# A change to a kernel

A Trainium2 kernel in raw Bass. Each change is traced through the code before it is run; then its result is given, and at the end why.

## The inputs

From the reference program:

~~~python
kernel_name = 'mk_adaln_d1_jaxref_r4_5ee368'
~~~

The reference program's inputs, by name, type and shape:

~~~text
L0_attn_x: float32 [4, 512, 512]
L0_attn_wq: float32 [512, 3072]
L0_attn_wkv_a: float32 [512, 192]
L0_attn_wkv_b: float32 [128, 4096]
L0_attn_wo: float32 [2048, 512]
L0_ffn_wa: float32 [512, 16]
L0_ffn_rg: float32 [16, 512, 256]
L0_ffn_rgb: float32 [16, 256]
L0_ffn_rw1: float32 [16, 512, 256]
L0_ffn_rb1: float32 [16, 256]
L0_ffn_rw2: float32 [16, 256, 512]
L0_ffn_rb2: float32 [16, 512]
L0_ffn_sg: float32 [2, 512, 256]
L0_ffn_sgb: float32 [2, 256]
L0_ffn_sw1: float32 [2, 512, 256]
L0_ffn_sb1: float32 [2, 256]
L0_ffn_sw2: float32 [2, 256, 512]
L0_ffn_sb2: float32 [2, 512]
L0_c: float32 [4, 512]
L0_wmod: float32 [512, 3072]
~~~

## The kernel

This version passes the check below. Parts that the changes do not touch are left out, as marked.

~~~python
from contextlib import ExitStack
import numpy as np
import concourse.bass as bass
from concourse import mybir
ALU = mybir.AluOpType
ACT = mybir.ActivationFunctionType
AX = mybir.AxisListType
F32 = mybir.dt.float32
F32R = mybir.dt.float32r
BF16 = mybir.dt.bfloat16
I32 = mybir.dt.int32
U32 = mybir.dt.uint32
B, S, D = 4, 512, 512
H, NOPE, ROPE, VD, LORA = 16, 128, 64, 128, 128
E, SH, F = 16, 2, 256
P = 128
DC = D // P
FC = F // P
TB = S // P
# ... lines 20 to 27 left out
NBLK = (B * S * TOP - E) // PB + E
NE = E + SH
VECS = 6
class Chain:
    def __init__(self, eng, sem, base=0):
        self.eng, self.sem, self.base, self.n = eng, sem, base, 0
# ... lines 34 to 36 left out
    def wait(self):
        self.n += 1
        self.eng.wait_ge(self.sem, self.base + self.n)
class Kernel:
    def __init__(self, nc, ctx, ins, out):
        self.nc, self.ctx, self.out = nc, ctx, out
        self.ins = ins
        self.sems = []
        d = lambda name, shape, dt: nc.dram_tensor(name, shape, dt, kind="Internal").ap()
        self.mod_d = d("mod_d", [B, VECS * D], F32)
        self.wqk_d = d("wqk_d", [H, P, 2, DC, P], F32)
        self.hT_d = d("hT_d", [B, P, DC, 2, S], F32)
        self.cT_d = d("cT_d", [B, P, 2, S], F32)
        self.kpe_d = d("kpe_d", [B, P, 2, S], F32)
        self.c_d = d("c_d", [B, P, TB, 2, P], F32)
        self.qpe_d = d("qpe_d", [B, H * HALF // P, P, P // HALF, S], F32)
        self.mhl_d = d("mhl_d", [H // 2, P, 2, 2, D], F32)
        self.w1s_d = d("w1s_d", [NE, P, DC, 2, 2 * F], F32)
        self.w2s_d = d("w2s_d", [NE, P, FC, 2, D], F32)
        self.base_d = d("base_d", [B, TB, P, D], F32)
        self.sum_d = d("sum_d", [B, TB, P, D], F32)
        self.h2_d = d("h2_d", [B * S, D], F32)
        self.xs_d = d("xs_d", [NBLK * PB, D], F32)
        self.y_d = d("y_d", [NBLK * PB, D], F32)
        self.ident = self.sb("ident", [P, P], F32)
    def sb(self, name, shape, dt, ctx=None):
        return (ctx or self.ctx).enter_context(self.nc.sbuf_tensor(name, shape, dt))
    def ps(self, name, shape, dt, ctx):
        return ctx.enter_context(self.nc.psum_tensor(name, shape, dt))
    def sem(self, name):
        self.sems.append(self.nc.alloc_semaphore(name=name))
        return self.sems[-1]
# ... lines 69 to 80 left out
class Front:
    def __init__(self, K, ctx):
        sb = lambda n, s, d: K.sb(n, s, d, ctx)
        self.x0 = sb("f_x0", [P, TB, D], F32)
        self.mask = sb("f_mask", [P, S], BF16)
        self.st = sb("f_st", [P, TB, 6], F32)
        self.mv = sb("f_mv", [P, TB, 2], F32)
        self.ve = sb("f_ve", [P, TB], F32)
        self.rs = sb("f_rs", [P, TB], F32)
        self.half = sb("f_half", [P, TB], F32)
        self.x_in, self.t_in = [K.sem("p_x_in0"), K.sem("p_x_in1")], K.sem("p_t_in")
        self.pch, self.dch, self.step_v = K.sem("p_pch"), K.sem("p_dch"), K.sem("p_step_v")
        self.var_ok, self.rstd_ok, self.x_n = K.sem("p_var_ok"), K.sem("p_rstd_ok"), K.sem("p_x_n")
    def stats(self, nc, dve, b, x, seen):
# ... lines 95 to 99 left out
        dve.wait_ge(ch.sem, ch.base + ch.n)
# ... lines 101 to 104 left out
        dve.wait_ge(ch.sem, ch.base + ch.n)
# ... lines 106 to 108 left out
        for t in range(TB):
            m = nc.vector.tensor_scalar(x[:, t], x[:, t], self.mv[:, t, 0:1], self.rs[:, t:t + 1], ALU.subtract, ALU.mult)
        m.then_inc(self.x_n, 1)
    def rstd(self, nc, pool, b):
# ... lines 113 to 120 stand in the diff
        self.wqk = K.sb("a_wqk", [P, 2, 2, DC, P], F32R, ctx)
        self.qpe = K.sb("a_qpe", [P, 2, S], F32R, ctx)
        self.rw = K.sb("a_rw", [P, 2, 2 * F + D // 2], F32, ctx)
        self.w_in, self.q_in = [K.sem("a_w_in0"), K.sem("a_w_in1")], [K.sem("a_q_in0"), K.sem("a_q_in1")]
        self.raw_in = [K.sem("a_raw_in0"), K.sem("a_raw_in1")]
        self.out_h, self.out_q = [K.sem("p_out_h0"), K.sem("p_out_h1")], [K.sem("p_out_q0"), K.sem("p_out_q1")]
        self.out_k, self.out_c = K.sem("p_out_k"), K.sem("p_out_c")
        self.out_s = [K.sem("w_out0"), K.sem("w_out1")]
        self.K = K
    def load_w(self, sp, g, u):
        sp.dma_start(self.wqk[:, u].rearrange("p s c n -> p (s c n)").bitcast(F32),
                     self.K.wqk_d[bass.ds(g % H, 1)].rearrange("a p s c n -> p (a s c n)")).then_inc(self.w_in[u], 16)
    def load_q(self, sp, g, u):
        sp.dma_start(self.qpe[:, u].bitcast(F32), self.K.qpe_d.rearrange("b g (h r) k n -> (b g h) (r k) n", r=HALF)[bass.ds(g, 1)]
                     .rearrange("a p n -> p (a n)")).then_inc(self.q_in[u], 16)
    def raw(self, sp, b, e, q, shared):
        g_, w_, d_ = ("sg", "sw1", "sw2") if shared else ("rg", "rw1", "rw2")
        one = bass.ds(e, 1)
        row = slice(q * P, (q + 1) * P)
        f_, o = slice(q // 2 * P, (q // 2 + 1) * P), q % 2 * (D // 2)
        ins = self.K.ins
        for n, src in enumerate((ins["L0_ffn_" + g_][one, row, :], ins["L0_ffn_" + w_][one, row, :],
                                 ins["L0_ffn_" + d_][one, f_, o:o + D // 2])):
            sp.dma_start(self.rw[:, b, n * F:(n + 1) * F], src.rearrange("a p f -> (a p) f")).then_inc(self.raw_in[b], 16)
    def stored(self, eng):
        for u in range(2):
            eng.wait_ge(self.out_h[u], 16 * (B // 2 + 1 - u))
            eng.wait_ge(self.out_q[u], 16 * (B * TB // 2 + 1))
            eng.wait_ge(self.out_s[u], 32 * (H // 2))
        eng.wait_ge(self.out_k, 16 * (P // HALF + 1) * B)
        eng.wait_ge(self.out_c, 16 * B)
class Weights:
    def __init__(self, K, ctx):
        sb = lambda n, s, d: K.sb(n, s, d, ctx)
        self.spare = sb("w_spare", [P, DC, 2, S], F32)
        self.hl = sb("w_hl", [P, 2, 2, D], F32R)
        self.ml = sb("w_ml", [P, 2, 2, D], F32R)
        self.wq = sb("w_wq", [P, 2, DC, P], F32)
        self.wo = sb("w_wo", [P, 2, D], F32)
        self.wkv = sb("w_wkv", [P, 2, KVD], F32)
        self.wqT = sb("w_wqT", [P, D], F32)
        self.kvT = sb("w_kvT", [P, KVD], F32)
        self.wm = sb("w_wm", [P, 2, DC, D], F32)
        self.mrow = sb("w_mrow", [B, 2, D], F32)
        self.msgn = sb("w_msgn", [B, D], F32)
        self.csT = sb("w_csT", [P, DC, B], F32)
def stage_front(K, N, X, A, W, modcol):
# ... lines 168 to 173 left out
    FEW = B - 1
# ... lines 175 to 180 left out
    with ExitStack() as ctx:
        sb = lambda n, s, d: K.sb(n, s, d, ctx)
        wpe = sb("p_wpe", [P, DC, 2, NG, 2, P], F32R)
        wc = sb("p_wc", [P, DC, 2, 2 * P], F32R)
        mc = sb("p_mc", [P, 2, 2, DC], F32)
        hT = [sb("p_hT", [P, DC, 2, S], F32R), A.hT[:, 0]]
        ck_ = sb("p_ck", [P, 2, 2, S], F32R)
        cr_ = sb("p_cr", [P, TB, 2, P], F32R)
        qs = sb("p_qs", [P, 2, 4, S], F32R)
# ... lines 190 to 195 left out
        tab = N.rows
        cs, csg = N.t[0:B, 0], N.t[0:B, 1]
        maskf = N.acc[:, 3, 0:P]
        ck = lambda b, n: A.cT[:, 0] if b == FEW and n == 0 else ck_[:, n]
        cr = lambda b: cr_ if b < FEW else A.cv
        wcst = N.h[:, :, :].rearrange("p a n -> p (a n)")[:, 0:DC * NC].rearrange("p (c n) -> p c n", c=DC)
        wst = qs[:, :, :, :].bitcast(F32).rearrange("p a b n -> p (a b n)").rearrange("p (c n) -> p c n", c=DC)
        px = K.ps("p_px", [P, 2, S], F32, ctx)
        pc = K.ps("p_pc", [P, 2, S], F32, ctx)
        pq = K.ps("p_pq", [P, 2, 2, S], F32, ctx)
        pw, pm = pq[:, 1, 0], pq[:, 1, 1]
        pr = pc[0:B, 1]
        w_in, wc_in, t_in, w_hi, w_lo = (K.sem("p_w_in"), K.sem("p_wc_in"), X.t_in, K.sem("p_w_hi"), K.sem("p_w_lo"))
        x_n, x_t, mc_ok = X.x_n, K.sem("p_x_t"), K.sem("p_mc_ok")
# ... lines 210 to 214 left out
        out_h, out_q, out_k, out_c = A.out_h, A.out_q, A.out_k, A.out_c
# ... lines 216 to 222 left out
        in_s, out_s = [K.sem("w_in0"), K.sem("w_in1")], A.out_s
        tr, ev, mm, s_hi, s_lo = K.sem("w_tr"), K.sem("w_ev"), K.sem("w_mm"), K.sem("w_hi"), K.sem("w_lo")
        def sync(sp):
            def load_x(b):
                sp.dma_start(xs[b % 2][:, :, :], K.ins["L0_attn_x"][batch(b)].rearrange("(t p) n -> p t n", p=P)).then_inc(X.x_in[b % 2], 16)
            def load(h):
                u = h % 2
                sp.dma_start(W.wq[:, u], K.ins["L0_attn_wq"].rearrange("(c p) n -> p c n", p=P)[
                    :, :, h * QD:h * QD + NOPE]).then_inc(in_s[u], 16)
                sp.dma_start(W.wkv[:, u], K.ins["L0_attn_wkv_b"][:, h * KVD:(h + 1) * KVD]).then_inc(in_s[u], 16)
                sp.dma_start(W.wo[:, u], K.ins["L0_attn_wo"][h * VD:(h + 1) * VD, :]).then_inc(in_s[u], 16)
            def load_mod(v):
                sp.dma_start(W.wm[:, v % 2], K.ins["L0_wmod"].rearrange("(c p) (v n) -> v p c n", p=P, n=D)[v]
                             ).then_inc(wm_in[v % 2], 16)
            def head(h):
# ... lines 238 to 242 left out
                sp.dma_start(K.wqk_d[h:h + 1].rearrange("a p s c n -> p (a s) (c n)"),
                             W.hl[:, u].bitcast(F32)).then_inc(out_s[u], 16)
                sp.dma_start(K.mhl_d[h // 2, :, u], W.ml[:, u].bitcast(F32)).then_inc(out_s[u], 16)
            def store_h(b):
                sp.wait_ge(h_hi, b * DC + DC)
                sp.wait_ge(h_lo, b * DC + DC)
                sp.dma_start(K.hT_d[batch(b)].rearrange("p c s n -> p (c s n)"),
                             hT[b % 2].rearrange("p c s n -> p (c s n)").bitcast(F32)).then_inc(out_h[b % 2], 16)
# ... lines 251 to 266 left out
            def store_mod(v):
                sp.wait_ge(mod_ok, v - 1)
                sp.dma_start(K.mod_d[:, v * D:(v + 1) * D], W.mrow[:, v % 2]).then_inc(mod_out[v % 2], 16)
            sp.dma_start(K.ident[:, :], K.ins["c_const"][0]).then_inc(const_in, 16)
# ... lines 271 to 282 left out
            sp.dma_start(N.rows[:, :, :], K.ins["c_rope"].rearrange("a p n -> p a n")).then_inc(t_in, 16)
# ... lines 284 to 287 left out
            for b in range(FEW):
                if b + 2 < B:
                    sp.wait_ge(x_t, b * DC + DC)
# ... lines 291 to 327 left out
        def gpsimd(pool):
# ... lines 329 to 339 left out
            nc.gpsimd.memset(X.mask[:, 0:S - P], 0.0).then_inc(mask_z, 1)
            pool.wait_ge(mask_in, 16)
            nc.gpsimd.tensor_copy(X.mask[:, S - P:S], maskf).then_inc(mask_z, 1)
# ... lines 343 to 350 left out
        def scalar(act):
            def h_high(b, c):
                v = b % 2
                act.wait_ge(x_t, b * DC + c + 1)
# ... lines 355 to 363 left out
            def take(h):
                act.wait_ge(tr, h + 1)
                nc.scalar.activation(W.wqT[:, :], pw, ACT.Copy).then_inc(ev, 1)
                nc.scalar.activation(W.kvT[:, :], pm[:, 0:KVD], ACT.Copy).then_inc(ev, 1)
            def high(h):
# ... lines 369 to 372 left out
                nc.scalar.activation(W.hl[:, u, 0], pw, ACT.Copy).then_inc(s_hi, 1)
                nc.scalar.activation(W.ml[:, u, 0], pm, ACT.Copy).then_inc(s_hi, 1)
# ... lines 375 to 437 left out
        def vector(dve):
# ... lines 439 to 446 left out
            def h_whole_low(b, c):
# ... lines 448 to 452 left out
                nc.vector.tensor_tensor(hT[v][:, c, 1], hf[:, c % 2], hT[v][:, c, 0].bitcast(F32), ALU.subtract).then_inc(h_lo, 1)
            def low(h):
                u = h % 2
                dve.wait_ge(s_hi, 2 * h + 1)
                nc.vector.tensor_tensor(W.hl[:, u, 1], pw, W.hl[:, u, 0].bitcast(F32), ALU.subtract).then_inc(s_lo, 1)
                dve.wait_ge(s_hi, 2 * h + 2)
                nc.vector.tensor_tensor(W.ml[:, u, 1], pm, W.ml[:, u, 0].bitcast(F32), ALU.subtract).then_inc(s_lo, 1)
# ... lines 460 to 494 left out
            def rotate(b, g):
                dve.wait_ge(qp, b * NG + g + 1)
                dve.wait_ge(rot, b * NG + g + 1)
                src = pq[:, g % 2 if b == FEW else 0]
# ... lines 499 to 507 left out
            nc.vector.tensor_copy(W.csT[:, :, :], pw[:, 0:DC * B].rearrange("p (c b) -> p c b", b=B)).then_inc(cs_ok, 1)
# ... lines 509 to 511 left out
            nc.vector.tensor_copy(W.mrow[:, 0], pw[0:B]).then_inc(row_ok, 1)
# ... lines 513 to 521 left out
            nc.vector.tensor_scalar(W.mrow[:, 1], pm[0:B], 1.0, None, ALU.add).then_inc(row_ok, 1)
# ... lines 523 to 561 left out
        def tensor(pe):
            def x_trans(b, c):
                if b or c >= 2:
                    pe.wait_ge(h_full, b * DC + c - 1)
                for t in range(TB):
                    m = nc.tensor.transpose(px[:, c % 2, t * P:(t + 1) * P], xs[b % 2][:, t, c * P:(c + 1) * P], K.ident[:, :])
                m.then_inc(x_t, 1)
            def product(out, b, w):
                h = hT[b % 2]
# ... lines 571 to 577 left out
            def turned(b):
                pe.wait_ge(c_lo, b + 1)
                for t in range(TB):
                    m = nc.tensor.transpose(pc[:, 0, t * P:(t + 1) * P], cf[:, t * P:(t + 1) * P], K.ident[:, :])
                m.then_inc(ct, 1)
            def transposes(h):
# ... lines 584 to 587 left out
                for c in range(DC):
                    nc.tensor.transpose(pw[:, c * P:(c + 1) * P], W.wq[:, u, c], K.ident[:, :])
                for n in range(2):
                    t = nc.tensor.transpose(pm[:, n * P:(n + 1) * P], W.wkv[:, u, n * P:(n + 1) * P], K.ident[:, :])
                t.then_inc(tr, 1)
            def products(h):
                pe.wait_ge(ev, 2 * h + 2)
                for c in range(DC):
                    nc.tensor.matmul(pw[:, c * P:(c + 1) * P], W.wqT[:, c * P:(c + 1) * P], W.kvT[:, 0:P], start=True, stop=True)
                nc.tensor.matmul(pm, W.kvT[:, P:2 * P], W.wo[:, h % 2], start=True, stop=True).then_inc(mm, 1)
            def mod(b, v):
# ... lines 599 to 602 left out
                for c in range(DC):
                    m = nc.tensor.matmul(pr, W.csT[:, c], W.wm[:, v % 2, c], start=c == 0, stop=c == DC - 1)
# ... lines 605 to 610 left out
            for c in range(DC):
                t = nc.tensor.transpose(pw[:, c * B:(c + 1) * B], csg[:, c * P:(c + 1) * P], K.ident[0:B, 0:B])
            t.then_inc(cs_t, 1)
            pe.wait_ge(cs_ok, 1)
            for v, row in enumerate((pw, pm)):
                pe.wait_ge(wm_in[v], 16)
                for c in range(DC):
                    m = nc.tensor.matmul(row[0:B], W.csT[:, c], W.wm[:, v, c], start=c == 0, stop=c == DC - 1)
# ... lines 619 to 624 left out
            for v in range(2):
                for c in range(DC):
                    o = (v * DC + c) * B
                    t = nc.tensor.transpose(pc[:, 0, o:o + B], W.mrow[:, v, c * P:(c + 1) * P], K.ident[0:B, 0:B])
# ... lines 629 to 670 left out
class SecondNorm:
    def __init__(self, K, ctx):
        self.K = K
        sb = lambda n, s, d: K.sb(n, s, d, ctx)
        self.acc = sb("n_acc", [P, TB, D], F32)
        self.x = sb("n_x", [P, TB, D], F32)
        self.t = sb("n_t", [P, TB, D], F32)
        self.h = sb("n_h", [P, TB, D], F32)
        self.rows = sb("n_rows", [P, 4, D], F32)
        self.b2 = sb("n_b2", [P, D], F32)
        self.st = sb("n_st", [P, TB, 6], F32)
        self.mv = sb("n_mv", [P, TB, 2], F32)
        self.ve = sb("n_ve", [P, TB], F32)
        self.rs = sb("n_rs", [P, TB], F32)
        self.half = sb("n_half", [P, TB], F32)
# ... lines 686 to 690 left out
    def prepare(self, pool):
# ... lines 692 to 696 left out
        for e in range(SH):
            pool.dma_start(self.t[:, e], ins[e:e + 1, :].broadcast_to([P, D])).then_inc(self.loaded, 16)
        pool.wait_ge(self.loaded, 16 * SH)
        self.chain.after(nc.gpsimd.tensor_tensor(self.b2[:, :], self.t[:, 0], self.t[:, 1], ALU.add))
    def load(self, pool, b):
        K = self.K
# ... lines 703 to 709 stand in the diff
        size = 1 if freed is None else TB
        def tiles(out, a, b_, op, sem):
            for i in range(0, TB, size):
                ins = tt(out[:, i:i + size], a[:, i:i + size], b_(i), op)
                if sem is ch.sem:
                    ins.then_inc(sem, 1)
                    ch.n += 1
            if sem is ch.sem:
                pool.wait_ge(ch.sem, ch.base + ch.n)
            else:
                ins.then_inc(sem, 1)
        row = lambda v: lambda i: self.rows[:, v:v + 1].broadcast_to([P, size, D])
        tile_of = lambda src: lambda i: src[:, i:i + size]
        tiles(t, self.acc, row(0), ALU.mult, ch.sem)
        if freed is None:
            nc.gpsimd.memset(self.acc[:, :, :], 0.0).then_inc(self.acc_used, 1)
        else:
            pool.sem_inc(freed, 1)
# ... lines 728 to 733 stand in the diff
            ch.n += 1
        pool.wait_ge(ch.sem, ch.base + ch.n)
        tiles(h, h, row(2), ALU.mult, ch.sem)
        tiles(h, h, row(1), ALU.add, ch.sem)
        if ready is None:
            pool.dma_start(K.h2_d[b * S:(b + 1) * S].rearrange("(t p) n -> p t n", p=P), h[:, :, :]).then_inc(self.h2_out, 16)
        else:
            pool.sem_inc(ready, 1)
        tiles(t, h, lambda i: self.b2[:, :].unsqueeze(1).broadcast_to([P, size, D]), ALU.add, ch.sem)
        tiles(t, t, row(3), ALU.mult, ch.sem)
        tiles(base, x, tile_of(t), ALU.add, ch.sem)
# ... lines 745 to 759 left out
def stage_attention(K, N, X, A, front, rotated, mask_z):
# ... lines 761 to 766 left out
    CW = 2 * F + D // 2
    EXTRA = SH * DC
    with ExitStack() as ctx:
        sb = lambda n, s, d: K.sb(n, s, d, ctx)
        hT, cT, kpe, cv = A.hT, A.cT, A.kpe, A.cv
        wqk, qpe, rw, w_in, q_in, raw_in = A.wqk, A.qpe, A.rw, A.w_in, A.q_in, A.raw_in
        qT = sb("a_qT", [P, 2, S], F32R)
# ... lines 774 to 779 left out
        oT = sb("a_oT", [P, 4, 2, S], F32R)
# ... lines 781 to 783 left out
        psX = K.ps("a_psX", [P, 512], F32, ctx)
        psY = K.ps("a_psY", [P, 512], F32, ctx)
        psT = K.ps("a_psT", [P, 2, 512], F32, ctx)
        psS = K.ps("a_psS", [P, 3, 512], F32, ctx)
        psZ = K.ps("a_psZ", [P, 512], F32, ctx)
# ... lines 789 to 798 left out
        ws_out = [K.sem("a_ws_out0"), K.sem("a_ws_out1")]
# ... lines 800 to 808 left out
        DBL = (10, 12)
        EARLY = DBL[0] * 4
# ... lines 811 to 841 left out
        def chunks(g, u, phase):
            if phase == 1:
                return [(0, 2 * g - EARLY), (1, 2 * g - EARLY + 1)]
            return [(u, g + (EXTRA if phase else 0))]
        with nc.Block() as block:
            @block.sync
            def _(sp):
                load_w = lambda g, u: A.load_w(sp, g, u)
                load_q = lambda g, u: A.load_q(sp, g, u)
                raw = lambda b, e, q, shared: A.raw(sp, b, e, q, shared)
# ... lines 852 to 854 left out
                def keep(b, e, q):
                    one, o = bass.ds(e, 1), q % 2 * (D // 2)
                    sp.dma_start(K.w1s_d[one, :, q].rearrange("a p s f -> (a p) s f"),
                                 ws[:, b, :, 0:2 * F].bitcast(F32)).then_inc(ws_out[b], 16)
                    sp.dma_start(K.w2s_d[one, :, q // 2, :, o:o + D // 2].rearrange("a p s n -> (a p) s n"),
                                 ws[:, b, :, 2 * F:CW].bitcast(F32)).then_inc(ws_out[b], 16)
                def head(g, e, v, u, early, phase, more):
# ... lines 862 to 871 left out
                    if phase == 1:
                        n = g - EARLY
                        sp.wait_ge(sp_lo, 2 * g - EARLY + 1)
                        keep(0, e, q)
                        raw(0, (g + 1) // 4, (g + 1) % 4, False)
                        sp.wait_ge(sp_lo, 2 * g - EARLY + 2)
                        keep(1, E + n // DC, n % DC)
                        if n + 1 < EXTRA:
# ... lines 880 to 882 left out
                    else:
                        sp.wait_ge(sp_lo, g + (EXTRA if phase else 0) + 1)
                        keep(u, e, q)
                        if isinstance(g, int) and g == EARLY - 1:
# ... lines 887 to 894 left out
                A.stored(sp)
# ... lines 896 to 899 left out
                with sp.Fori(2, DBL[0] - 1) as m:
                    four(m, 4, 0)
                four(DBL[0] - 1, 4, 0)
                for m in range(*DBL):
# ... lines 904 to 909 stand in the diff
            @block.gpsimd
            def _(pool):
                def load(b):
                    s = b % 2
                    pool.dma_start(hT[:, s].rearrange("p c s n -> p (c s n)").bitcast(F32),
# ... lines 915 to 927 left out
                A.stored(pool)
# ... lines 929 to 938 left out
                for b in range(1, B):
# ... lines 940 to 953 left out
                    pool.wait_ge(N.loaded, 16 * SH + 32 * b)
                    N.steps(pool, b - 1, b - 1, N.x[:, :, :])
                    pool.dma_start(K.base_d[b - 1].rearrange("t p n -> p t n"), N.x[:, :, :]).then_inc(N.base_out, 16)
# ... lines 957 to 962 stand in the diff
                def exps(g):
                    for i in range(TB):
                        act.wait_ge(mx, g * 4 + i + 1)
# ... lines 966 to 979 left out
                def p_high(g):
                    for k, (src, dst, _) in enumerate(groups):
                        act.wait_ge(pt, g * 3 + k + 1)
                        nc.scalar.activation(pT[:, 0, dst], src, ACT.Copy).then_inc(p_hi, 1)
                def split_high(b, i):
                    act.wait_ge(raw_in[b], (i // 2) * 48 + 48)
                    act.wait_ge(ws_out[b], (i // 2) * 32 + 32)
                    nc.scalar.activation(ws[:, b, 0], rw[:, b], ACT.Copy).then_inc(sp_hi, 1)
                def pair(n, v, early, last, phase, _):
                    for u in range(2):
# ... lines 990 to 998 left out
                        if u:
                            if not early:
                                A.stored(act)
# ... lines 1002 to 1006 left out
                for b in range(2):
                    act.sem_inc(ws_out[b], 32)
# ... lines 1009 to 1013 left out
            def _(dve):
# ... lines 1015 to 1023 left out
                def softmax(g, between):
                    for i in range(TB):
# ... lines 1026 to 1028 left out
                        nc.vector.tensor_tensor_reduce(out=pr[i], in0=score[i][:, 0:w], in1=mask[:, S - w:S], scale=-1.0,
# ... lines 1030 to 1041 left out
                def p_low(g):
                    for k, (src, dst, _) in enumerate(groups):
                        dve.wait_ge(p_hi, g * 3 + k + 1)
                        nc.vector.tensor_tensor(pT[:, 1, dst], src, pT[:, 0, dst].bitcast(F32), ALU.subtract).then_inc(p_lo, 1)
# ... lines 1046 to 1048 left out
                def add_out(n, t, src=psZ[:, :]):
# ... lines 1050 to 1053 left out
                    nc.vector.tensor_tensor(acc[:, t], src, acc[:, t], ALU.add).then_inc(ac, 1)
                def pair(n, v, early, last, phase, norm):
                    for u in range(2):
# ... lines 1057 to 1072 left out
                        if norm is not None:
# ... lines 1074 to 1082 left out
            def _(pe):
                def qproj(g, u, transposed):
# ... lines 1085 to 1087 left out
                    h_ = lambda c, s: hT[:, bass.ds((g // H) % 2, 1), c, s].rearrange("p a n -> p (a n)")
                    split3(nc, psX[:, :], [(wqk[:, u, 0, c], wqk[:, u, 1, c], h_(c, 0), h_(c, 1))
                                           for c in range(DC)]).then_inc(qp, 1)
                def scores(g, u):
# ... lines 1092 to 1094 left out
                    for i in range(TB):
# ... lines 1096 to 1098 left out
                        k_ = lambda src, s: src[:, bass.ds((g // H) % 2, 1), s, 0:w].rearrange("p a n -> p (a n)")
# ... lines 1100 to 1104 left out
                def values(g):
# ... lines 1106 to 1109 left out
                    for j in range(TB):
                        q0 = min(j, 2) * P
                        o = OFF[j] - (j * P - q0)
                        w = S - q0
                        for cs, ps in ((0, 0), (0, 1), (1, 0)):
                            m = nc.tensor.matmul(psY[:, q0:S], cv[:, j, cs], pT[:, ps, o:o + w], start=n == 0, stop=n == 11)
                            n += 1
                    m.then_inc(pv, 1)
                def transposes(g):
                    pe.wait_ge(nr, g * 4 + 4)
                    for k, (dst, _, parts) in enumerate(groups):
                        for j, o in parts:
                            for i in range(j, TB):
                                m = nc.tensor.transpose(dst[:, o + (i - j) * P:o + (i - j + 1) * P],
                                                        pr[i][:, j * P:(j + 1) * P], K.ident[:, :])
# ... lines 1125 to 1151 left out
                pe.sem_inc(ot, 1)
                qproj(0, 0, 0)
                pe.wait_ge(*rotated)
                run(pe, pair)
# ... lines 1156 to 1162 stand in the diff
    RS = 3
    XS = 4
    NA = 8
    NS = E + E * E + NBLK + P
# ... lines 1167 to 1173 stand in the diff
        hT = ring1
        yT = ring2[:, 1:RS].rearrange("p r f s n -> p (r f) s n")
        got = ring1[:, 0:RS].rearrange("p r c s n -> p (r c s) n").bitcast(F32)
        ys = sb("s_y", [P, 2, D], F32)
        gbr = sb("s_gb", [P, D], F32)
        with ExitStack() as own:
            lt = sb("s_lt", [2 * E, S], F32, own)
        oh = sb("s_oh", [P, XS, P], F32R)
        with ExitStack() as own:
            hx = sb("s_hx", [P, 2, TB, D], F32, own)
        with ExitStack() as own:
            xT = sb("s_xT", [P, 2, 2, DC, PB], F32R, own)
            eT = sb("s_eT", [P, 2, 2, FC, PB], F32R, own)
            bs = sb("s_bs", [P, 2, 2 * F], F32R, own)
        at = sb("s_at", [P, NA, D], F32)
        bst = lt[0:2 * SH, 0:F]
        bT = sb("s_bT", [P, FC, 2 * SH], F32)
# ... lines 1191 to 1203 left out
        nb, first, base = sb("s_nb", [P, E], F32), sb("s_first", [P, E], F32), sb("s_base", [P, E], F32)
        bef = sb("s_bef", [P, 2, NBLK], F32)
        bt = N.acc
        small = N.rows[:, 0, 0:NS]
        trif = N.rows[:, 1, 0:P]
        braw = N.rows[0:48, 2:4]
        xg = N.rows
# ... lines 1211 to 1218 left out
        before = small[:, E:E + E * E].rearrange("p (e f) -> p e f", f=E)
        blk = small[:, E + E * E:E + E * E + NBLK]
        gb4 = N.h
        total = [N.rows, N.t, N.acc, N.x]
        turns = [*range(2 * TB, LAST * TB), *range(2 * TB), *range(LAST * TB, NT)]
        AHEAD = 3
        pg = K.ps("s_pg", [P, 2, 2, S], F32, ctx)
        po = K.ps("s_po", [P, 2, D], F32, ctx)
        px = K.ps("s_px", [P, S], F32, ctx)
        pl = K.ps("s_pl", [P, S], F32, ctx)
        pr, pn = pl[:, 0:NT * E], pl[:, NT * E:NT * E + E]
        py = pl[:, 0:FC * PB]
# ... lines 1231 to 1237 stand in the diff
        x_t, h_hi, h_lo = sem("x_t"), sem("h_hi"), sem("h_lo")
        lg, lt_ok, lg_t, wa_zero = sem("lg"), sem("lt_ok"), sem("lg_t"), sem("wa_zero")
        gate, up, ge, y_ok, y_hi, y_lo = sem("gate"), sem("up"), sem("ge"), sem("y_ok"), sem("y_hi"), sem("y_lo")
# ... lines 1241 to 1243 left out
        xs_out = many("xs_out", B)
        pre1_in, pre2_in, rw1_in, rw2_in = many("pre1_in", RS), many("pre2_in", RS), many("rw1_in", RS), many("rw2_in", RS)
        landed1, landed2 = sem("landed1"), sem("landed2")
        x_in, tr, x_hi, x_lo = many("x_in", XS), sem("tr"), sem("x_hi"), sem("x_lo")
# ... lines 1248 to 1250 left out
        oo, yo_ok, y_out = sem("oo"), sem("yo_ok"), many("y_out", 2)
        r_in, s_in, g4_in = many("r_in", NT), many("s_in", LAST - 1), sem("g4_in")
        a_ok, cch, o_ok, o_out = sem("a_ok"), sem("cch"), sem("o_ok"), many("o_out", NA)
        N.sems("s_")
        turn = lambda c, b: b * DC + c
        spot = lambda c, b: po[:, 1] if b and c % 2 else (px[:, :] if b else pgf[:, c])
# ... lines 1257 to 1273 left out
        with nc.Block() as block:
            @block.sync
            def _(sp):
                def rows(b, s):
                    sp.dma_start(hx[:, s], K.h2_d[b * S:(b + 1) * S].rearrange("(t p) n -> p t n", p=P)).then_inc(hx_in[s], 16)
                def weights(dst1, dst2, e, s1, s2):
                    if dst1 is not None:
                        sp.dma_start(dst1.rearrange("p c s n -> p (c s n)").bitcast(F32),
                                     K.w1s_d[e].rearrange("p c s n -> p (c s n)")).then_inc(s1, 16)
                    if dst2 is not None:
                        sp.dma_start(dst2.rearrange("p f s n -> p (f s n)").bitcast(F32),
                                     K.w2s_d[e].rearrange("p f s n -> p (f s n)")).then_inc(s2, 16)
                def sums(b):
                    sp.dma_start(bt[:, :, :], K.base_d[b].rearrange("t p n -> p t n")).then_inc(bt_in, 16)
                def gbs(b):
                    sp.dma_start(gbr[:, :], K.mod_d[b:b + 1, 5 * D:6 * D].broadcast_to([P, D])).then_inc(gb_in, 16)
                def keep(b):
                    sp.wait_ge(base_ok, b * TB + TB)
# ... lines 1292 to 1304 stand in the diff
                    weights(None, w2[:, e], E + e, None, sw2_in[e])
                gbs(0)
                sp.wait_ge(acc_free, 1)
                sums(0)
                sp.wait_ge(up, NU)
                weights(ring1[:, 0], ring2[:, 0], 0, pre1_in[0], pre2_in[0])
# ... lines 1311 to 1314 left out
                for p in (0, 32):
                    for n, (name, o) in enumerate((("rgb", 0), ("rb1", F))):
                        sp.dma_start(braw[p:p + E, 0, o:o + F], K.ins["L0_ffn_" + name]).then_inc(br_in, 16)
# ... lines 1318 to 1323 left out
                weights(ring1[:, 1], None, 1, pre1_in[1], None)
                sp.wait_ge(xs_out[2], 16 * TB * TOP)
                rows(0, 0)
# ... lines 1327 to 1331 left out
                weights(ring1[:, 2], None, 2, pre1_in[2], None)
# ... lines 1333 to 1342 left out
                sp.wait_ge(sh_o, LAST * TB)
                for e in (1, 2):
                    weights(None, ring2[:, e], e, None, pre2_in[e])
# ... lines 1346 to 1367 left out
                    sp.dma_start(K.out[t // TB, (t % TB) * P:(t % TB + 1) * P, :], at[:, i % NA]).then_inc(o_out[i % NA], 16)
                for i in range(NA):
                    sp.wait_ge(o_out[i], 16 * (NT // NA))
            @block.gpsimd
# ... lines 1372 to 1378 stand in the diff
                        for k in range(TOP):
                            n = b * TB + t
# ... lines 1381 to 1392 stand in the diff
                    pool.sem_inc(landed1, 1)
                    pool.wait_ge(pre2_in[e], 16)
                    pool.sem_inc(landed2, 1)
                pool.wait_ge(tab_ok, 1)
                def expert(e, i, s):
                    pool.wait_ge(oo, pool.value_load(lead[0:1, bass.ds(e - 2, 1)], min_val=1, max_val=NBLK))
                    pool.sem_inc(step_p, 1)
                    pool.dma_start(ring1[:, s].rearrange("p c s n -> p (c s n)").bitcast(F32),
                                   K.w1s_d[bass.ds(e, 1)].rearrange("a p c s n -> (a p) (c s n)")).then_inc(rw1_in[s], 16)
# ... lines 1402 to 1425 left out
            def _(act):
                def h_high(b, c):
                    act.wait_ge(x_t, turn(c, b) + 1)
                    nc.scalar.activation(hT[:, b, c, 0], spot(c, b), ACT.Copy).then_inc(h_hi, 1)
                def logits(b):
                    act.wait_ge(lg, b + 1)
                    src = px if b == LAST else po[:, 0]
                    nc.scalar.activation(lt[:, :], src[0:2 * E, :], ACT.Copy).then_inc(lt_ok, 1)
                def gelu(b, m):
# ... lines 1435 to 1440 left out
                    nc.scalar.activation(ys[:, m % 2], pg[:, m % 2, 0], ACT.Gelu, bias=bT[:, m % FC, m // FC:m // FC + 1]).then_inc(ge, 1)
# ... lines 1442 to 1446 left out
                act.wait_ge(wa_in, 48)
# ... lines 1448 to 1462 left out
                h_high(LAST, 0)
                h_high(LAST, 1)
                logits(2)
                y_high(0, 3)
                h_high(LAST, 2)
                h_high(LAST, 3)
                logits(LAST)
# ... lines 1470 to 1492 left out
                def step(j, u):
# ... lines 1494 to 1503 left out
                    nc.scalar.activation(y2[:, u % 2], pg[:, u % 2, 0, 0:F], ACT.Gelu).then_inc(eg, 1)
# ... lines 1505 to 1507 left out
                    nc.scalar.activation(eT[:, u % 2, 0], py.rearrange("p (f n) -> p f n", f=FC), ACT.Copy).then_inc(e_hi, 1)
# ... lines 1509 to 1516 left out
                for m in range(NU):
                    gelu(LAST, m)
                    y_high(LAST, m)
# ... lines 1520 to 1524 left out
            def _(dve):
# ... lines 1526 to 1529 left out
                def h_low(b, c):
                    dve.wait_ge(h_hi, turn(c, b) + 1)
                    tt_(hT[:, b, c, 1], spot(c, b), hT[:, b, c, 0].bitcast(F32), ALU.subtract).then_inc(h_lo, 1)
                def times(b, m):
# ... lines 1534 to 1536 left out
                    v.scalar_tensor_tensor(out=ys[:, m % 2], in0=pg[:, m % 2, 1], scalar=bT[:, m % FC, SH + m // FC:SH + m // FC + 1],
# ... lines 1538 to 1541 left out
                def update(b, t):
                    n = b * TB + t
                    dst, gb = (bt[:, t], gbr[:, :]) if b < LAST else (N.x[:, t], gb4[:, b])
# ... lines 1545 to 1551 left out
                    tt_(ys[:, t % 2], po[:, t % 2], gb, ALU.mult).then_inc(so_ok, 1)
# ... lines 1553 to 1570 left out
                def bases():
# ... lines 1572 to 1577 left out
                    ch.after(v.tensor_scalar(base[:, :], first[:, :], float(PB), None, ALU.mult))
                    ch.after(tt_(rank, pr.rearrange("p (t e) -> p t e", e=E), under(base[:, :]), ALU.add))
# ... lines 1580 to 1607 left out
                tt_(two[:, :], K.ident[0:2 * E, 0:E], K.ident[0:2 * E, E:2 * E], ALU.add)
# ... lines 1609 to 1612 left out
                dve.wait_ge(bias_t, 1)
                v.tensor_copy(bT[:, :, :], po[:, 0, 0:FC * 2 * SH].rearrange("p (f a) -> p f a", f=FC)).then_inc(bias_ok, 1)
# ... lines 1615 to 1625 left out
                h_low(LAST, 0)
                h_low(LAST, 1)
                times(0, 3)
                y_low(0, 3)
                h_low(LAST, 2)
                h_low(LAST, 3)
# ... lines 1632 to 1659 left out
                def rows(k, j, u):
                    dve.wait_ge(oo, k + 1)
                    dve.wait_ge(y_out[u % 2], j)
                    v.tensor_copy(yo[:, u % 2], po[:, u % 2]).then_inc(yo_ok, 1)
# ... lines 1664 to 1673 left out
                def step(j, u):
# ... lines 1675 to 1678 left out
                    tt_(y2[:, u % 2], pg[:, u % 2, 0, F:2 * F], y2[:, u % 2], ALU.mult).then_inc(em, 1)
                    if past(j, u, 1):
                        rows(k - 1, (j * 2 + (u - 1) // 2) * 16 + 16, u + 1)
                    dve.wait_ge(e_hi, k + 1)
                    tt_(eT[:, u % 2, 1], py.rearrange("p (f n) -> p f n", f=FC), eT[:, u % 2, 0].bitcast(F32),
                        ALU.subtract).then_inc(e_lo, 1)
                blocks(dve, step)
                rows(NBLK - 1, (NBLK - 1) // 2 * 16 + 16, NBLK - 1)
                done = [0]
                def combine(its):
# ... lines 1689 to 1697 left out
                    for k, i in enumerate(its):
                        b, t = turns[i] // TB, turns[i] % TB
                        dve.wait_ge(cch, n + len(its) + k + 1)
                        if b < LAST - 1:
# ... lines 1702 to 1705 left out
                for m in range(NU):
                    times(LAST, m)
                    y_low(LAST, m)
                    combine(tiles_m[m])
                for t in range(TB):
                    update(LAST, t)
                    combine(tiles_t[t])
                combine(tiles_e)
            @block.tensor
            def _(pe):
                def x_trans(b, c):
# ... lines 1717 to 1723 stand in the diff
                def router(b):
                    pe.wait_ge(h_lo, turn(DC - 1, b) + 1)
                    if b:
                        pe.wait_ge(lt_ok, b)
                    dst = px[:, :] if b == LAST else po[:, 0]
                    for c in range(DC):
                        for s_ in range(2):
                            m = nc.tensor.matmul(dst, wa[:, c], hT[:, b, c, s_], start=c + s_ == 0, stop=c + s_ == DC)
# ... lines 1732 to 1738 left out
                def first_(b, m, a, done):
                    n = b * NU + m
                    e, f = m // FC, m % FC
                    if a == 0 and n >= 2:
                        pe.wait_ge(y_ok, n - 1)
                    if b == 0:
                        pe.wait_ge(sw1_in[e], 16)
                        if m == 0:
                            pe.wait_ge(h_lo, DC)
                    o = slice(a * F + f * P, a * F + (f + 1) * P)
                    split3(nc, pg[:, m % 2, a], [(w1[:, e, c, 0, o], w1[:, e, c, 1, o], hT[:, b, c, 0], hT[:, b, c, 1])
                                                 for c in range(DC)]).then_inc(done, 1)
                def second(b, t):
# ... lines 1752 to 1754 left out
                    if i == 0:
                        pe.wait_ge(y_lo, NU)
                        for e in range(SH):
                            pe.wait_ge(sw2_in[e], 16)
                    q = slice(t * P, (t + 1) * P)
                    split3(nc, po[:, t % 2], [(yT[:, m, 0, q], yT[:, m, 1, q], w2[:, m // FC, m % FC, 0], w2[:, m // FC, m % FC, 1])
                                              for m in range(NU)]).then_inc(sh_o, 1)
                def part(b, t, ms):
                    for m in ms:
                        q = slice(t * P, (t + 1) * P)
                        o, y, w = po[:, t % 2], yT[:, m, :, q], w2[:, m // FC, m % FC]
# ... lines 1766 to 1769 left out
                def first_two(b):
                    if b == LAST:
# ... lines 1772 to 1780 left out
                def order():
# ... lines 1782 to 1784 left out
                    for t in range(NT - 1):
                        nc.tensor.matmul(pr[:, (t + 1) * E:].rearrange("p (t e) -> p t e", e=E), ones[:, :],
                                         mb[:, t:t + 1].broadcast_to([P, NT - 1 - t, E]), start=False, stop=t == NT - 2)
# ... lines 1788 to 1804 stand in the diff
                    x_trans(1 + m, 2)
                    x_trans(1 + m, 3)
                pe.wait_ge(wa_ok, 1)
                pe.wait_ge(bias_ok, 1)
# ... lines 1809 to 1815 left out
                pe.wait_ge(h3_ok, 1)
                x_trans(LAST, 0)
                x_trans(LAST, 1)
                router(2)
                first_(0, 3, 1, up)
                x_trans(LAST, 2)
                x_trans(LAST, 3)
                by_token(2)
                second(0, 0)
                router(LAST)
                second(0, 1)
                by_token(LAST)
# ... lines 1828 to 1840 left out
                def trans(k, j, u):
# ... lines 1842 to 1844 left out
                    for c in range(DC):
                        m = nc.tensor.transpose(px[:, c * P:(c + 1) * P], xg[:, u % XS, c * P:(c + 1) * P], K.ident[:, :])
# ... lines 1847 to 1867 left out
                def out(k, u, e, s):
# ... lines 1869 to 1871 left out
                    for f in range(FC):
                        nc.tensor.matmul(po[:, u % 2], eT[:, u % 2, 0, f], w(f, 0), start=f == 0, stop=False)
                        nc.tensor.matmul(po[:, u % 2], eT[:, u % 2, 0, f], w(f, 1), start=False, stop=False)
                        nc.tensor.matmul(po[:, u % 2], eT[:, u % 2, 1, f], w(f, 0), start=False, stop=False)
                    nc.tensor.matmul(po[:, u % 2], oh[:, u], bs[:, 1], start=False, stop=True).then_inc(oo, 1)
                def step(k, e, s, old):
# ... lines 1878 to 1886 left out
                    for f in range(FC):
                        m = nc.tensor.transpose(py[:, f * PB:(f + 1) * PB], y2[:, u % 2, f * P:(f + 1) * P], K.ident[:, :])
# ... lines 1889 to 1897 left out
                pe.wait_ge(y_ok, LAST * NU)
                pe.wait_ge(so_ok, LAST * TB)
# ... lines 1900 to 1906 left out
                for m in range(NU):
                    first_(LAST, m, 0, gate)
                    first_(LAST, m, 1, up)
                first_two(LAST)
                second(LAST, 2)
                second(LAST, 3)
def program(nc, ins, out):
    with ExitStack() as ctx:
        K = Kernel(nc, ctx, ins, out)
# ... lines 1916 to 1930 stand in the diff
def constants():
    inv = (np.float32(1.0) / np.float32(10000.0) ** (np.arange(HALF, dtype=np.float32) * np.float32(2.0)
                                                     / np.float32(ROPE))).astype(np.float32)
    ang = (np.arange(S, dtype=np.float32)[:, None] * inv[None, :]).astype(np.float32)
# ... lines 1935 to 1943 left out
def kernel(**inputs):
# ... lines 1945 to 1948 left out
    for name, a in [(n, inputs[n]) for n in _INS] + list(constants().items()):
        a = np.ascontiguousarray(a)
        arrays[f"in_{name}"] = a
        ins[name] = nc.dram_tensor(f"in_{name}", a.shape, mybir.dt.from_np(a.dtype), kind="ExternalInput").ap()
    out = nc.dram_tensor("out_0", (B, S, D), F32, kind="ExternalOutput").ap()
# ... lines 1954 to 1956 left out
~~~

## The check

Each version is built for the chip and then run in the instruction-level simulator with its race detector on. The run must end, and the outputs must be finite and agree with the reference within bounds. A version can fail by a data race, a semaphore race, a deadlock, NaN or inf, wrong values, a read of memory that it has not written, or a refusal by the build. The simulator fills memory that was never written with NaN and refuses most reads of bytes that still belong to an earlier tile.

## Change 1, to the kernel above

~~~diff
--- before.py
+++ after.py
@@ -113,8 +113,8 @@
         pool.wait_ge(self.var_ok, b + 1)
         nc.gpsimd.tensor_tensor(self.rs[:, :], self.ve[:, :], self.half[:, :], ALU.pow).then_inc(self.rstd_ok, 1)
 class Batch:
-    def __init__(self, K, ctx):
-        self.hT = K.sb("a_hT", [P, 2, DC, 2, S], F32R, ctx)
+    def __init__(self, K, ctx, hT):
+        self.hT = hT
         self.cT = K.sb("a_cT", [P, 2, 2, S], F32R, ctx)
         self.kpe = K.sb("a_kpe", [P, 2, 2, S], F32R, ctx)
         self.cv = K.sb("a_cv", [P, TB, 2, P], F32R, ctx)
@@ -703,7 +703,7 @@
         pool.dma_start(self.x[:, :, :], K.ins["L0_attn_x"][b].rearrange("(t p) n -> p t n", p=P)).then_inc(self.loaded, 16)
         pool.dma_start(self.rows[:, :, :].rearrange("p v n -> p (v n)"),
                        K.mod_d[b:b + 1, 2 * D:6 * D].broadcast_to([P, 4 * D])).then_inc(self.loaded, 16)
-    def steps(self, pool, b, n, base, freed=None, ready=None):
+    def steps(self, pool, b, n, base, freed=None, ready=None, held=None):
         K, nc, tt = self.K, self.K.nc, self.K.nc.gpsimd.tensor_tensor
         ch = self.chain
         x, t, h = self.x, self.t, self.h
@@ -728,6 +728,8 @@
         tiles(x, t, tile_of(x), ALU.add, self.x1_ok)
         pool.wait_ge(self.var_ok, n + 1)
         ch.after(tt(self.rs[:, :], self.ve[:, :], self.half[:, :], ALU.pow))
+        if held is not None:
+            pool.wait_ge(*held)
         for i in range(TB):
             nc.gpsimd.tensor_scalar(self.h[:, i], self.x[:, i], self.mv[:, i, 0:1], self.rs[:, i:i + 1],
                                     ALU.subtract, ALU.mult).then_inc(ch.sem, 1)
@@ -904,6 +906,9 @@
                     four(m, 4, 1)
                 with sp.Fori(DBL[1], B * H // 4 - 1) as m:
                     four(m, 4, 2)
+                sp.wait_ge(ws_out[1], 32 * (EARLY // 2 + EXTRA + 1))
+                sp.dma_start(hT[:, 0].rearrange("p c s n -> p (c s n)").bitcast(F32),
+                             K.w1s_d[E].rearrange("p c s n -> p (c s n)")).then_inc(K.shared_in, 16)
                 four(B * H // 4 - 1, 4, 2, True)
                 for b in range(2):
                     sp.wait_ge(ws_out[b], 32 * ((B * H + EXTRA) // 2 + 1))
@@ -957,6 +962,7 @@
                     pool.wait_ge(N.base_out, 16 * b)
                     pool.wait_ge(N.h2_out, 16 * b)
                     N.load(pool, b)
+                pool.dma_start(N.h[:, :, :], K.h2_d[0:S].rearrange("(t p) n -> p t n", p=P)).then_inc(K.rows_in, 16)
                 pool.wait_ge(N.loaded, 16 * SH + 32 * B)
             @block.scalar
             def _(act):
@@ -1156,7 +1162,7 @@
                 values(B * H - 1)
                 for i, (n, t) in enumerate(rest):
                     output(n, n % 2, t, ends[i % 2], 1 if i else 0)
-def stage_ffn(K, N):
+def stage_ffn(K, N, w1):
     nc = K.nc
     NU = SH * FC
     LAST = B - 1
@@ -1167,7 +1173,6 @@
     JL = NBLK // XS
     with ExitStack() as ctx:
         sb = lambda n, s, d, c=ctx: K.sb(n, s, d, c)
-        w1 = sb("s_w1", [P, SH, DC, 2, 2 * F], F32R)
         w2 = sb("s_w2", [P, SH, FC, 2, D], F32R)
         ring1 = sb("s_ring1", [P, B, DC, 2, S], F32R)
         ring2 = sb("s_ring2", [P, RS, FC, 2, D], F32R)
@@ -1231,7 +1236,7 @@
         pgf = pg[:, :, :, :].rearrange("p a b n -> p (a b) n")
         sem = lambda n: K.sem("s_" + n)
         many = lambda n, c: [K.sem(f"s_{n}{i}") for i in range(c)]
-        hx_in, sw1_in, sw2_in, wa_in = many("hx_in", 2), many("sw1_in", SH), many("sw2_in", SH), sem("wa_in")
+        hx_in, sw1_in, sw2_in, wa_in = many("hx_in", 2), [K.shared_in, sem("sw1_in1")], many("sw2_in", SH), sem("wa_in")
         gb_in, bt_in, bt_out, c_in, br_in = sem("gb_in"), sem("bt_in"), sem("bt_out"), sem("c_in"), sem("br_in")
         h3_ok, acc_free, base3 = sem("h3_ok"), sem("acc_free"), sem("base3")
         bias_t, bias_ok, wa_hi, wa_ok = sem("bias_t"), sem("bias_ok"), sem("wa_hi"), sem("wa_ok")
@@ -1292,13 +1297,10 @@
                     sp.dma_start(K.sum_d[b].rearrange("t p n -> p t n"), bt[:, :, :]).then_inc(bt_out, 16)
                 def load_x(k, u):
                     sp.dma_start(xg[:, u], K.xs_d[bass.ds(k * PB, PB), :]).then_inc(x_in[u], 16)
-                rows(0, 0)
                 sp.dma_start(waf[:, :, :], K.ins["L0_ffn_wa"].rearrange("(c p) e -> p c e", p=P)).then_inc(wa_in, 16)
                 sp.dma_start(bst[0:SH], K.ins["L0_ffn_sgb"]).then_inc(wa_in, 16)
                 sp.dma_start(bst[SH:2 * SH], K.ins["L0_ffn_sb1"]).then_inc(wa_in, 16)
-                weights(w1[:, 0], None, E, sw1_in[0], None)
                 rows(1, 1)
-                sp.wait_ge(x_t, DC)
                 rows(2, 0)
                 weights(w1[:, 1], None, E + 1, sw1_in[1], None)
                 for e in range(SH):
@@ -1372,7 +1374,7 @@
             def _(pool):
                 N.chain = Chain(pool, N.pch)
                 nc.gpsimd.memset(ones[:, :], 1.0).then_inc(zero, 1)
-                N.steps(pool, LAST, 0, N.x[:, :, :], acc_free, h3_ok)
+                N.steps(pool, LAST, 0, N.x[:, :, :], acc_free, h3_ok, (x_t, DC))
                 pool.sem_inc(base3, 1)
                 def spread(b, src):
                     for t in range(TB):
@@ -1381,12 +1383,12 @@
                             pool.indirect_dma_start(out=K.xs_d, out_offset=bass.IndirectOffsetOnAxis(ap=pos[:, k, n:n + 1], axis=0),
                                                     in_=src[:, t], in_offset=None).then_inc(xs_out[b], 16)
                 pool.wait_ge(pos_ok, 1)
-                pool.wait_ge(hx_in[0], 32)
+                pool.wait_ge(hx_in[0], 16)
                 spread(2, hx[:, 0])
                 pool.wait_ge(hx_in[1], 16)
                 spread(1, hx[:, 1])
                 spread(LAST, N.h)
-                pool.wait_ge(hx_in[0], 48)
+                pool.wait_ge(hx_in[0], 32)
                 spread(0, hx[:, 0])
                 for e in range(RS):
                     pool.wait_ge(pre1_in[e], 16)
@@ -1717,7 +1719,7 @@
                     n = turn(c, b)
                     if n >= 6:
                         pe.wait_ge(h_lo, n - 1)
-                    src = N.h if b == LAST else hx[:, b % 2]
+                    src = N.h if b in (0, LAST) else hx[:, b % 2]
                     for t in range(TB):
                         m = nc.tensor.transpose(spot(c, b)[:, t * P:(t + 1) * P], src[:, t, c * P:(c + 1) * P], K.ident[:, :])
                     m.then_inc(x_t, 1)
@@ -1788,17 +1790,18 @@
                     for t in range(NT):
                         r = nc.tensor.matmul(pn, ones[:, :], mb[:, t], start=t == 0, stop=t == NT - 1)
                     r.then_inc(ranks, 1)
-                pe.wait_ge(hx_in[0], 16)
+                pe.wait_ge(K.rows_in, 16)
                 for c in range(DC):
                     x_trans(0, c)
-                pe.wait_ge(wa_in, 48)
-                for f in range(FC):
-                    m = nc.tensor.transpose(po[:, 0, f * 2 * SH:(f + 1) * 2 * SH], bst[:, f * P:(f + 1) * P],
-                                            K.ident[0:2 * SH, 0:2 * SH])
-                m.then_inc(bias_t, 1)
                 for m in range(2):
                     first_(0, m, 0, gate)
-                    pe.wait_ge(hx_in[1 - m], 16 + 16 * m)
+                    if m == 0:
+                        pe.wait_ge(wa_in, 48)
+                        for f in range(FC):
+                            t = nc.tensor.transpose(po[:, 0, f * 2 * SH:(f + 1) * 2 * SH], bst[:, f * P:(f + 1) * P],
+                                                    K.ident[0:2 * SH, 0:2 * SH])
+                        t.then_inc(bias_t, 1)
+                    pe.wait_ge(hx_in[1 - m], 16)
                     x_trans(1 + m, 0)
                     x_trans(1 + m, 1)
                     first_(0, m, 1, up)
@@ -1916,15 +1919,17 @@
         K_N = ExitStack()
         with K_N:
             N = SecondNorm(K, K_N)
+            with ExitStack() as own:
+                W = Weights(K, own)
+            hT = K.sb("a_hT", [P, 2, DC, 2, S], F32R, K_N)
+            K.rows_in, K.shared_in = nc.alloc_semaphore(name="x_rows_in"), nc.alloc_semaphore(name="x_shared_in")
             modcol = N.b2[:, 0:B * 2 * DC].rearrange("p (b v c) -> p b v c", b=B, v=2)
             with ExitStack() as att:
+                A = Batch(K, att, hT)
                 X = Front(K, att)
-                with ExitStack() as own:
-                    W = Weights(K, own)
-                A = Batch(K, att)
                 stage_attention(K, N, X, A, *stage_front(K, N, X, A, W, modcol))
             K.free_sems()
-            stage_ffn(K, N)
+            stage_ffn(K, N, hT)
 _INS = ["L0_attn_x", "L0_attn_wq", "L0_attn_wkv_a", "L0_attn_wkv_b", "L0_attn_wo", "L0_ffn_wa", "L0_ffn_rg",
         "L0_ffn_rgb", "L0_ffn_rw1", "L0_ffn_rb1", "L0_ffn_rw2", "L0_ffn_rb2", "L0_ffn_sg", "L0_ffn_sgb",
         "L0_ffn_sw1", "L0_ffn_sb1", "L0_ffn_sw2", "L0_ffn_sb2", "L0_c", "L0_wmod"]
~~~

### Trace

1. The hunks in diff order:
 - `Batch` takes `hT` instead of allocating `a_hT`.
 - `steps` gains `held`, a pool wait before the first write of `h`.
 - Attention sync, before the last `four`: wait on `ws_out[1]`, then DMA `w1s_d[E]` into `hT[:, 0]`, incrementing `shared_in`.
 - Attention pool, after the loop: DMA `h2_d[0:S]` into `N.h`, incrementing `rows_in`.
 - `stage_ffn` takes `w1`; `s_w1` is gone; `sw1_in[0]` is `K.shared_in`.
 - FFN sync: the first `rows(0, 0)`, the `w1[:, 0]` load and the `x_t` wait are removed.
 - FFN pool: `held=(x_t, DC)`; the `hx_in[0]` waits drop from 32/48 to 16/32.
 - `x_trans`: source `N.h` for b = 0 and b = 3.
 - PE: waits on `rows_in`; the bias transposes move after `first_(0, 0, 0, gate)`; the `hx_in` threshold is 16 for both m.
 - `program`: order is W (freed), hT, A, X; two semaphores are allocated outside `K.sems`.

2. Layout. W per partition: spare 16384, hl 8192, ml 8192, wq 4096, wo 4096, wkv 2048, wqT 2048, kvT 1024, wm 16384, mrow 4096, msgn 2048, csT 64, which is 68672 bytes. Over it lie hT (2·4·2·512·4 = 32768), cT 8192, kpe 8192, cv 4096, wqk 8192, qpe 4096 and rw 6144, which is 71680. Could X, now above A, overlap live W? X starts at base + 71680, above 68672. Offsets of W against hT and A are unchanged, and W.spare still coincides with `A.hT[:, 0]`. The attention total is unchanged. In the FFN, 32 KiB of `s_w1` becomes 32 KiB of hT directly above N. No growth. Shapes match: [P, SH, DC, 2, 2F] = [P, 2, 4, 2, 512], both F32R.

3. Early load into `hT[:, 0]`. Who still reads slot 0? `qproj` reads slot `(g // H) % 2`: g = 32..47 use 0, g = 48..63 use 1. The preceding `Fori(12, 15)` runs heads 48..59, and for g = 59 sync waits for `sp_lo` of at least 59 + 8 + 1 = 68. DVE produces that count among its attention pairs, in order, well after heads beyond 47. PE matmuls start and complete in program order, so batch 2's reads lie behind it. The exact interleave in `pair` is left out, but the margin is about twelve heads. The last pool load of slot 0 (batch 2) was consumed by PE before this. Slot 1, still in use by batch 3, is not touched.

4. Source `w1s_d[E]`. It is written by `keep(1, E + n // DC, n % DC)` with n = 0..3, at g = 40..43. Increments on `ws_out[1]`: initial 32; odd g below 40 gives 20 keeps; g = 40..47 gives 8; total 32·29 = 928. The wait is 32·(20 + 8 + 1) = 928. Phase 2 has added 6 more odd keeps (49..59). Can later increments fill this count while an E store is in flight? `split_high` waits `ws_out[b] >= (i // 2) * 32 + 32` before reusing the slot, and sync's `sp_lo` wait sits behind it. So when keep 34 is issued, 33 keeps have completed, and the value is already at least 32·34 = 1088. The threshold is met by settled increments only.

5. `rows_in` DMA. At b = 3 pool has waited `h2_out` at 48, so every store from `N.h`, and the batch 0 store to `h2_d`, has landed. The last engine read of h, `tiles(t, h, ...)`, ends with the `ch.sem` wait. WAR and RAW are closed. Both sides are fp32 with 128 partitions, a legal plain DMA.

6. Stage crossing. Both DMAs are issued in the attention block, and their semaphores are waited for only in the FFN. Does `free_sems` clear their semaphores? They come from `nc.alloc_semaphore` directly and are not in `K.sems`; the body of `free_sems` is left out, so no reset is shown. Their destinations are in K_N and are not reallocated.

7. `N.h` in the FFN. PE waits `rows_in` at 16, then does four `x_trans(0, c)` into the four `pg` banks, making `x_t` 4. Pool's `steps` first writes `h` in `tensor_scalar`, now behind `x_t >= 4`. The earlier steps write t, acc and x; `rs` is separate. PE's first four transposes wait on nothing from pool, so there is no cycle. `x_trans(LAST)` follows `h3_ok`.

8. `hx_in[0]` counts. `rows(2, 0)` gives 16 and the later `rows(0, 0)` gives 32. PE at m = 0 waits `hx_in[1]` at 16 for batch 1, and at m = 1 `hx_in[0]` at 16 for batch 2. Pool waits 16 before `spread(2)` and 32 before `spread(0)`. The second load is issued only after `xs_out[2]`, hence after slot 0's spread and after the routing for `pos_ok`. The removed sync wait on `x_t` protected `hx[:, 0]` from being overwritten while it held batch 0; batch 0 no longer sits there.

9. Moved bias transposes. `first_(0, 0, 0)` waits `h_lo >= 4`, and `bias_t` now comes after it. Could DVE wait `bias_t` before issuing the four `h_low(0, c)`? That would deadlock. The wait stands at line 1613; lines 1609 to 1612 are left out, as are 1580 to 1607, with room for the batch 0 loop before it. The 11 lines after it would hold the batch 1 and 2 lows and the times and y_low calls. The order is not visible, so this stays the open risk and no fault is shown. Act's `wa_in` wait rests on DMAs alone.

10. `po[:, 0]`: after the bias, `x_trans(1, ·)` writes px and `po[:, 1]`. `router(0)` comes after `bias_ok`, so the bank is not overwritten early. `bst` aliases `lt`, but `logits(0)` needs `lg` from the later router. Renaming the result to `t` keeps loop variable `m` intact for `if m == 0`.

11. `w1[:, 1]` is loaded after the attention block, whose sync ends on the `ws_out` totals covering E + 1. `first_` waits `sw1_in[e]` for both: e = 0 is `shared_in` at 16, e = 1 is `s_sw1_in1`.

12. Forecast: no printed line yields a fault. The riskiest new access is the load into `hT[:, 0]`, closed by the `sp_lo` wait of head 59 and by slot parity. The residual risks are the DVE order around `bias_t` and the unseen `free_sems`. A pass is expected.

Verdict before the run: it passes the check (chance of passing: 82 in 100).

### Result

The version passed the check. It also gave the right result on a Trainium2 chip.

## Why change 1 passed

A near version failed with a data race:

~~~text
RaceCondition: Single-core race (core 0)
WRITE(p_wpe) without proper synchronization with prior op WRITE(w_wkv) that updates w_in1 to 32, but this WRITE only waited on w_in1 >= 0. The prior op is SDMA packets on HWDGE queue of SP (qSPDynamicHW) engines 0,1,2,3,4,5,6,7,8,9,10,11,12,13,14,15 (#16 on engine 0).
Prior Instruction I-68 :  SP DMACopy out=[dt.float32@w_wkv_set+256:[[512, 128], [1, 256]]] in=[dt.float32@in_L0_attn_wkv_b_set+256:[[4096, 128], [1, 256]]] queue=qSPDynamicHW mode=Copy oob_is_err=True cce_op=AluOpType.bypass single_packet=False ant_dge_precooked=True  update:S[w_in1]+=16
[cut]
~~~

From that version to this one:

~~~diff
--- before.py
+++ after.py
@@ -1920,12 +1920,12 @@
         with K_N:
             N = SecondNorm(K, K_N)
+            with ExitStack() as own:
+                W = Weights(K, own)
             hT = K.sb("a_hT", [P, 2, DC, 2, S], F32R, K_N)
             K.rows_in, K.shared_in = nc.alloc_semaphore(name="x_rows_in"), nc.alloc_semaphore(name="x_shared_in")
             modcol = N.b2[:, 0:B * 2 * DC].rearrange("p (b v c) -> p b v c", b=B, v=2)
             with ExitStack() as att:
+                A = Batch(K, att, hT)
                 X = Front(K, att)
-                with ExitStack() as own:
-                    W = Weights(K, own)
-                A = Batch(K, att, hT)
                 stage_attention(K, N, X, A, *stage_front(K, N, X, A, W, modcol))
             K.free_sems()
~~~

The easy place to break was the overlay of `W`, which is freed before its DMAs run, so later allocations reuse its bytes. `W` takes 68672 bytes per partition. In this version it starts right above `N`, and `a_hT` (32768) plus the rest of `A` (38912) cover 71680 bytes from the same base. `Front` and every `p_` buffer of `stage_front` therefore lie above it. The line that keeps it right is `W = Weights(K, own)` before `hT = K.sb("a_hT", ...)`, with `A = Batch(K, att, hT)` before `X = Front(K, att)`.

The near version allocated `hT` and `X` first, then overlaid only the 38912 bytes of `A` on `W`. `wpe`, the first buffer printed in `stage_front`'s stack, then began at offset 38912 of `W` and, at no less than 8192 bytes, covered `w_wkv` at 40960 to 43008. The message names that pair: a write of `p_wpe` against the `load(h)` DMA into the second half of `w_wkv`, with `w_in1` waited only to 0. The deciding rule, that both writes need an order, comes from the message; the overlap comes from the code.

The other moved accesses are held by `held=(x_t, DC)` for `N.h`, by the wait on `ws_out[1]` with the `sp_lo` waits before it for `hT[:, 0]`, and by `h2_out` for the rows.

The trace in hindsight. The forecast was right. Step 2 decided it: 71680 against 68672 is the right comparison, though it tests only `X` and never names `p_wpe`, the `p_` buffer that raced in the near version. Two clauses of step 7 are false. "The earlier steps write t, acc and x": this call passes `acc_free`, so the memset is skipped and `acc` is only read. "wait on nothing from pool": they wait on `rows_in`, from a DMA that Pool issued in the attention stage; there is still no cycle. The reason at the end of step 10 is false too: `if m == 0` is tested before the inner loop, and it is `hx_in[1 - m]`, `x_trans(1 + m, ...)` and `first_(0, m, 1, up)` after it that need `m` intact. Steps 3, 6 and 9 rested on left-out lines (the order in `pair`, `free_sems`, the Vector order around `bias_t`). The result shows no race and no deadlock there in this version.

To carry over. When a buffer is pulled out of a group that overlays freed but still used memory, add up in bytes whether what now lies over that memory still covers it, and name the first buffer allocated past the cover.
